# A change to a kernel

A Trainium2 kernel in raw Bass. Each change is traced through the code before it is run; then its result is given, and at the end why.

## The inputs

From the reference program:

~~~python
kernel_name = 'mk_decoder_postln_d2_seqx_r4_89a94b'
~~~

The reference program's inputs, by name, type and shape:

~~~text
x: float32 [8, 256, 512]
ctx_2048: float32 [8, 256, 512]
L0_attn_w_qkv: float32 [1536, 512]
L0_attn_w_out: float32 [512, 512]
L0_xattn_Wq: float32 [512, 512]
L0_xattn_bq: float32 [512]
L0_xattn_Wkv: float32 [512, 1024]
L0_xattn_bkv: float32 [1024]
L0_xattn_Wp: float32 [512, 512]
L0_xattn_bp: float32 [512]
L0_ffn_W0: float32 [2048, 512]
L0_ffn_bias0: float32 [2048]
L0_ffn_W1: float32 [512, 2048]
L0_ffn_bias1: float32 [512]
L1_attn_W_in: float32 [512, 1024]
L1_attn_conv_w: float32 [512, 512, 4]
L1_attn_conv_b: float32 [512]
L1_attn_W_x: float32 [512, 160]
L1_attn_W_dt: float32 [128, 512]
L1_attn_b_dt: float32 [512]
L1_attn_A_log: float32 [512, 16]
L1_attn_D: float32 [512]
L1_attn_W_out: float32 [512, 512]
L1_xattn_Wq: float32 [512, 512]
L1_xattn_Wg: float32 [512, 512]
L1_xattn_bg: float32 [512]
L1_xattn_Wkv: float32 [1024, 512]
L1_xattn_Wo: float32 [512, 512]
L1_ffn_gate: float32 [8, 512]
L1_ffn_expert_bias: float32 [8]
L1_ffn_w1: float32 [8, 256, 512]
L1_ffn_w2: float32 [8, 512, 256]
L1_ffn_w3: float32 [8, 256, 512]
L1_ffn_shared_w1: float32 [256, 512]
L1_ffn_shared_w2: float32 [512, 256]
L1_ffn_shared_w3: float32 [256, 512]
~~~

## The kernel

This version passes the check below. Parts that the changes do not touch are left out, as marked.

~~~python
from contextlib import ExitStack
import concourse.bass as bass
from concourse import mybir
F32 = mybir.dt.float32
F16 = mybir.dt.float16
BF16 = mybir.dt.bfloat16
F32R = mybir.dt.float32r
I32 = mybir.dt.int32
I16 = mybir.dt.int16
U8 = mybir.dt.uint8
ALU = mybir.AluOpType
ACT = mybir.ActivationFunctionType
AX = mybir.AxisListType
P = 128
B, S, D = 8, 256, 512
T = B * S
TT = T // P
TB = S // P
KD = D // P
H, HD = 16, 32
HQ = P // HD
EPS = 1e-5
SCALE = 1.0 / float(HD) ** 0.5
ROUND = 12582912.0
LN255 = 5.541263545158426
# ... lines 26 to 31 stand in the diff
    def __call__(self, ins):
        self.n += 1
        ins.then_inc(self.sem, 1)
        self.eng.wait_ge(self.sem, ONE + self.turn * self.per + self.n)
# ... lines 36 to 39 left out
        ins = v.bn_stats(ln.stats[:, t, :], y[:, t, :])
# ... lines 41 to 43 left out
def normalise_seen(v, chain, y, out, ln, n):
    for t in range(TB):
        ins = v.bn_aggr(ln.moments[:, t, :], ln.stats[:, t, :])
    chain(ins)
    v.tensor_scalar(ln.shifted[:, :], ln.moments[:, :, 1], EPS, None, ALU.add).then_inc(ln.shifted_ready, 1)
    v.wait_ge(ln.rstd_ready, ONE + n + 1)
    for t in range(TB):
        ins = v.tensor_scalar(out[:, t, :], y[:, t, :], ln.moments[:, t, 0:1], ln.rstd[:, t:t + 1],
                              ALU.subtract, ALU.mult)
    return ins
def inverse_root(g, ln, n):
    g.wait_ge(ln.shifted_ready, ONE + n + 1)
    g.tensor_tensor(ln.rstd[:, :], ln.shifted[:, :], ln.minus_half[:, :], ALU.pow).then_inc(ln.rstd_ready, 1)
# ... lines 57 to 59 left out
        self.moments = p.sb("moments", [P, TB, 2])
        self.shifted = p.sb("shifted", [P, TB])
        self.rstd = p.sb("rstd", [P, TB])
# ... lines 63 to 67 left out
def flat(a):
    return a.rearrange("p a b -> p (a b)")
# ... lines 70 to 78 left out
def to_features(pe, dst, w, at, xT, tiles=KD):
    for m in range(tiles):
        for c in range(KD):
            ins = pe.matmul(dst[:, m, :], w[:, c, at + m * P:at + (m + 1) * P], xT[:, c, :],
                            start=(c == 0), stop=(c == KD - 1))
    return ins
def to_tokens(pe, dst, xT, w, at=0, width=D, tiles=KD, first=True, last=True):
# ... lines 86 to 92 left out
def inverse_roots(g, ln, count=B):
# ... lines 94 to 106 left out
def both_stored(stored, count):
    def wait(eng):
        for s in (0, 1):
            eng.wait_ge(stored[s], ONE + 16 * count)
# ... lines 111 to 122 left out
    def sb(self, name, shape, dt=F32):
        return self.stack.enter_context(self.nc.sbuf_tensor(f"{self.name}_{name}", shape, dt, side=self.side))
    def sb_scratch(self, name, shape, dt=F32):
        return self.scratch.enter_context(self.nc.sbuf_tensor(f"{self.name}_{name}", shape, dt, side=self.side))
    def ps(self, name, shape, dt=F32):
        return self.stack.enter_context(self.nc.psum_tensor(f"{self.name}_{name}", shape, dt))
    def sem(self, name, start=ONE):
        self.sems.append(self.nc.alloc_semaphore(name=f"{self.name}_{name}"))
        if start:
            self.nc.gpsimd.sem_inc(self.sems[-1], start)
        return self.sems[-1]
# ... lines 134 to 139 left out
        for sem in self.sems:
# ... lines 141 to 143 left out
def tokens(dram, b):
    return dram.rearrange("(b t p) d -> p b t d", p=P, t=TB)[:, bass.ds(b, 1), :, :].rearrange("p b t d -> p (b t) d")
# ... lines 146 to 150 left out
def self_attention(nc, A, x_in, x_out, hold):
    K, V, Y, Q = range(4)
    TURNS = 3 * KD + TB
    with Phase(nc, "sa", "left") as p:
        y_out = p.sb("y_out", [P, TB, D])
        y = p.sb("y", [P, TB, D])
        ln = Norm(p)
        consts = p.sem("consts"); mask_loaded = p.sem("mask_loaded"); w_loaded = [p.sem(f"w_{name}_loaded") for name in "qkv"]; wo_loaded = p.sem("wo_loaded")
        x_loaded = p.sem("x_loaded"); res_loaded = p.sem("res_loaded"); stored = p.sem("stored")
        wide_full = [p.sem(f"wide_full{i}") for i in (0, 1)]; wide_free = [p.sem(f"wide_free{i}") for i in (0, 1)]
        sc_ps = p.sem("sc_ps"); sc_read = p.sem("sc_read")
        neg_ready = p.sem("neg_ready"); prob_ready = p.sem("prob_ready"); normed = p.sem("normed")
# ... lines 163 to 169 stand in the diff
            v.wait_ge(ln.stats_seen, ONE + 2 * n)
            v.sem_inc(v_waited, 1)
            for t in range(TB):
                ins = v.bn_aggr(ln.moments[:, t, :], ln.stats[:, t, :])
            ins.then_inc(chain_y, 1)
            v.wait_ge(chain_y, ONE + n)
            v.tensor_scalar(ln.shifted[:, :], ln.moments[:, :, 1], EPS, None, ALU.add).then_inc(ln.shifted_ready, 1)
            v.wait_ge(ln.rstd_ready, ONE + n)
            v.wait_ge(stored, ONE + 16 * (n - 1))
            for t in range(TB):
                ins = v.tensor_scalar(y_out[:, t, :], y[:, t, :], ln.moments[:, t, 0:1], ln.rstd[:, t:t + 1],
# ... lines 181 to 187 left out
        def late_sync(sp):
            sp.wait_ge(y_done, ONE + B)
            sp.dma_start(tokens(x_out, B - 1), y_out[:, :, :]).then_inc(stored, 16)
# ... lines 191 to 194 left out
        ident = p.sb("ident", [P, P])
# ... lines 196 to 202 left out
        prob = [p.sb(f"prob{j}", [P, HQ, 3 * P]) for j in range(KD)]
        probT = [p.sb(f"probT{i}", [P, HQ, P]) for i in range(3)]
        top = p.sb("top", [P, HQ, 2])
        neg = [p.sb(f"neg{s}", [P, HQ, 2]) for s in (0, 1)]
# ... lines 207 to 214 stand in the diff
        tp = p.ps("tp", [P, HQ, P])
        block = p.block()
        def run(eng, step):
# ... lines 218 to 241 left out
        def _(sp):
            sp.dma_start(ident[:, :], A["ident"]).then_inc(consts, 16)
            sp.dma_start(x[:, :, :], tokens(x_in, 0)).then_inc(x_loaded, 16)
# ... lines 245 to 248 left out
            def step(n, s, post, back, after, later):
                if post:
                    sp.wait_ge(y_done, ONE + n - 1)
                    sp.dma_start(y[:, :, :], tokens(x_in, n - 1)).then_inc(res_loaded, 16)
                if later and not (isinstance(n, int) and n + 3 >= B):
                    sp.wait_ge(tp_ps, ONE + turn(n, 1, 3) + 1)
                    sp.dma_start(x[:, :, :], tokens(x_in, n + 3)).then_inc(x_loaded, 16)
                if post and not (isinstance(n, int) and n == B):
                    sp.wait_ge(y_done, ONE + n)
                    sp.dma_start(tokens(x_out, n - 1), y_out[:, :, :]).then_inc(stored, 16)
                if isinstance(n, int) and n == B - 3:
                    ahead.fetch_values(sp)
                if isinstance(n, int) and n == B - 2:
                    ahead.fetch(sp)
                    sp.wait_ge(stored, ONE + 32)
                    ahead.fetch_inputs(sp)
            run(sp, step)
# ... lines 266 to 282 stand in the diff
            def step(n, s, post, back, after, later):
                def scores(n, s, j):
                    pe.wait_ge(sc_read, ONE + n * KD + j)
                    if j == 0:
                        pe.wait_ge(wide_free[1], ONE + uses(n - 1, K) + 1)
                    for at, q_at, k_at, width in ((0, 0, 0, P), (P, P, 0, S)):
                        for r in range(HQ):
                            rows = slice(r * HD, (r + 1) * HD)
                            ins = pe.matmul(sc[:, r, at:at + width], q[s][rows, j, q_at:q_at + P],
                                            k[s][rows, j, k_at:k_at + width], start=True, stop=True,
                                            tile_position=(r * HD, 0))
                    ins.then_inc(sc_ps, 1)
                def turned(j, i, src):
                    pe.wait_ge(tp_sb, ONE + turn(n, j, i))
                    for r in range(HQ):
                        ins = pe.transpose(tp[:, r, :], src(r), ident[:, :])
# ... lines 299 to 303 left out
                def values(j):
# ... lines 305 to 308 left out
                    for to, t, part, start, stop in ((0, 0, 0, True, True), (1, 0, 1, True, False), (1, 1, 2, False, True)):
                        for r in range(HQ):
                            rows = slice(r * HD, (r + 1) * HD)
# ... lines 312 to 351 left out
                for j, use in enumerate((K, V, Y, Q)):
# ... lines 353 to 375 left out
                    if j < TB:
                        if later:
                            if j == 0:
                                pe.wait_ge(x_loaded, ONE + 16 * (n + 3))
# ... lines 380 to 386 left out
        def _(act):
# ... lines 388 to 397 left out
            def step(n, s, post, back, after, later):
                def keep(use, i):
# ... lines 400 to 405 left out
                    act.activation(out, src, ACT.Copy).then_inc(wide_free[i], 1)
# ... lines 407 to 415 left out
                for j, use in enumerate((K, V, Y, Q)):
# ... lines 417 to 428 left out
                    if back:
# ... lines 430 to 432 left out
                        act.activation(oT[s][:, j, :], oT_psum[:, :], ACT.Copy).then_inc(oT_sb, 1)
# ... lines 434 to 508 left out
def cross_projections(nc, A, x_in, keep):
    MOVES = 1 + TB * H // 8
    with Phase(nc, "xp", "right") as p:
# ... lines 512 to 522 left out
        x_loaded = [p.sem(f"x_loaded{s}") for s in (0, 1)]
# ... lines 524 to 533 left out
        def fetch(sp):
            sp.dma_start(keep.ident[:, :], A["ident"]).then_inc(consts, 16)
# ... lines 536 to 538 left out
        def fetch_values(sp):
            sp.dma_start(b_v[:, :], A["L0_xattn_bkv"][D:2 * D].rearrange("(k p) -> p k", p=P),
                         allow_slow_non_contiguous=True).then_inc(b_v_loaded, 16)
# ... lines 542 to 544 left out
        def load_x(sp, n, s):
            sp.dma_start(x[s][:, :, :], tokens(x_in, n)).then_inc(x_loaded[s], 16)
        def load_c(sp, n, s):
            sp.dma_start(cT[s][:, :, :], tiled(A["ctxT"])[:, :, bass.ds(n * S, S)]).then_inc(c_loaded[s], 16)
# ... lines 549 to 607 left out
        def _(pe):
# ... lines 609 to 632 left out
            def step(n, s, has_move):
# ... lines 634 to 642 left out
                pe.wait_ge(x_loaded[s], ONE + (n - s) * 8 + 16)
# ... lines 644 to 671 left out
            for i in range(B):
# ... lines 673 to 676 left out
                for t in range(TB):
                    for m in range(KD):
                        at = (i * TB + t) * P
# ... lines 680 to 683 left out
        def _(act):
            act.wait_ge(consts, ONE + 48)
            act.activation(keep.ident_b[:, :], keep.ident[:, :], ACT.Copy).then_inc(ident_b_ready, 1)
# ... lines 687 to 699 left out
            def step(n, s, has_move):
# ... lines 701 to 705 left out
                act.activation(flat(xT[:, :, :]), flat(wide[0][:, :, :]), ACT.Copy).then_inc(xT_sb, 1)
# ... lines 707 to 717 left out
        def _(v):
# ... lines 719 to 721 left out
            def step(n, s, has_move):
# ... lines 723 to 741 left out
                into, at = (vT[0], n * S) if static else (vT[1], (n - B // 2) * S)
# ... lines 743 to 758 left out
            def quarter(i, m):
                at = i % 2 * 2 * S
# ... lines 761 to 801 left out
def cross_heads(nc, keep):
    with Phase(nc, "xh", "left") as p:
# ... lines 804 to 812 left out
        waited = p.sem("waited"); v_ready = p.sem("v_ready")
        loaded = [p.sem(f"loaded{s}") for s in range(SLOTS)]; sp_waited = p.sem("sp_waited")
        def load(sp, h, s):
            for a in range(3):
                rows = slice(a * HD, (a + 1) * HD)
# ... lines 818 to 878 left out
        def _(pe):
# ... lines 880 to 884 left out
            def score_to_see(h, s, t, k, fresh=False):
                out, at, n = look(t, k)
# ... lines 887 to 1020 left out
def cross_output(nc, A, x_in, x_out, keep):
    with Phase(nc, "xo", "right") as p:
        y_out = [p.sb(f"y_out{s}", [P, TB, D]) for s in (0, 1)]
        ln = Norm(p)
# ... lines 1025 to 1029 left out
        x_loaded = [p.sem(f"x_loaded{s}") for s in (0, 1)]
        stored = [p.sem(f"stored{s}") for s in (0, 1)]
# ... lines 1032 to 1161 left out
def gelu_ffn(nc, A, x_in, x_out, hold):
# ... lines 1163 to 1166 left out
    with Phase(nc, "gf", "left") as p:
        hold.conv_at = (nc.sbuf_base + 31) // 32 * 32
        w0 = [p.sb(f"w0_{i}", [P, KD, F], F32R) for i in (0, 1)]
        w1 = [[p.sb(f"w1_first{i}", [P, KF // 2, D], F32R) for i in (0, 1)]]
        y_out = p.sb("y_out", [P, 2, TB, D])
        ln = Norm(p)
        b0 = p.sb("b0", [P, KF])
        b1 = p.sb("b1", [P, D])
        ident = p.sb("ident", [P, P])
        x = [p.sb("x0", [P, TB, D])]
        whole = [p.sb_scratch(f"whole{i}", [P, CHUNK]) for i in (0, 1)]
# ... lines 1178 to 1181 left out
        x_loaded = [p.sem(f"x_loaded{s}") for s in (0, 1)]
        x_free = [p.sem(f"x_free{s}") for s in (0, 1)]
        stored = [p.sem(f"stored{s}") for s in (0, 1)]
        xT_ps = p.sem("xT_ps"); xT_half = p.sem("xT_half"); xT_sb = p.sem("xT_sb")
        hid_ps = p.sem("hid_ps"); hid_half = p.sem("hid_half"); hid_sb = p.sem("hid_sb")
        y_ps = p.sem("y_ps"); y_read = p.sem("y_read"); y_done = p.sem("y_done"); chain_v = p.sem("chain_v")
        chunks = [(A["W0T"], c) for c in range(KD)] + [(A["W1T"], c) for c in range(KD)]
# ... lines 1189 to 1192 left out
        def fetch(sp):
            sp.dma_start(ident[:, :], A["ident"]).then_inc(consts, 16)
            sp.dma_start(b1[:, :], over_partitions(A["L0_ffn_bias1"], D)).then_inc(consts, 16)
            sp.dma_start(b0[:, :], A["L0_ffn_bias0"].rearrange("(k p) -> p k", p=P),
                         allow_slow_non_contiguous=True).then_inc(consts, 16)
# ... lines 1198 to 1220 left out
        p.fetch, p.fetch_inputs, p.fetch_chunk, p.chunks = fetch, fetch_inputs, fetch_chunk, len(chunks)
# ... lines 1222 to 1241 left out
        p.sb("unused", [P, TB, D], F16)
# ... lines 1243 to 1387 left out
SUMMED = P + HQ
def state_space(nc, A, x_in, x_out, hold):
# ... lines 1390 to 1400 left out
    with Phase(nc, "ss", "right") as p:
# ... lines 1402 to 1404 left out
        ln = Norm(p)
        w_x = p.sb("w_x", [P, KD, DT + 2 * N])
        ident = p.sb("ident", [P, P])
# ... lines 1408 to 1415 left out
        x_loaded = p.sem("x_loaded"); res_loaded = p.sem("res_loaded"); stored = p.sem("stored")
# ... lines 1417 to 1424 left out
        def fetch(sp):
            sp.dma_start(ident[:, :], A["ident"]).then_inc(consts, 16)
            sp.dma_start(w_in[:, :, :], tiled(A["L1_attn_W_in"])).then_inc(w_loaded, 16)
            for tile, name in ((b_conv, "L1_attn_conv_b"), (b_dt, "L1_attn_b_dt"), (skip, "L1_attn_D")):
                sp.dma_start(tile[:, :], A[name].rearrange("(k p) -> p k", p=P),
                             allow_slow_non_contiguous=True).then_inc(consts, 16)
# ... lines 1431 to 1469 left out
        xs = [p.sb(f"xs{s}", [P, KD, S]) for s in (0, 1)]
# ... lines 1471 to 1482 left out
        hold.kv = [flat(a[:, :, :])[:, 0:KD * SUMMED] for a in (delta[0], du[0])]
# ... lines 1484 to 1508 left out
        def place(s, j):
# ... lines 1510 to 1568 left out
        def _(pe):
            pe.wait_ge(consts, ONE + 80)
            pe.wait_ge(w_loaded, ONE + 16)
            def step(q, s, post, back, mid, front):
# ... lines 1573 to 1763 left out
                def results(t):
# ... lines 1765 to 1811 left out
        def _(act):
            act.wait_ge(consts, ONE + 80)
            act.activation(flat(a[:, :, :]), flat(a[:, :, :]), ACT.Exp).then_inc(a_exp, 1)
            def step(q, s, post, back, mid, front):
# ... lines 1816 to 1843 left out
                def early_keep(b, j, last_j):
                    at = (KD - 1) * SUMMED
                    copy(hold.kv[b][:, 0:at], wait_filled(act, q, s, j)[:, 0:at], j)
                    copy(hold.kv[b][:, at:], wait_filled(act, q, s, last_j)[:, 0:SUMMED], last_j)
                def early_features(t, j):
                    src = wait_filled(act, q, s, j)
                    act.activation(early_exp[:, t, :], src[:, :], ACT.Relu, scale=-1.0)
                    act.activation(early_relu[:, t, :], src[:, :], ACT.Relu).then_inc(freed[place(s, j)], 1)
                    wait_read(act, q, s, j)
                    act.activation(early_exp[:, t, :], early_exp[:, t, :], ACT.Exp, scale=-1.0).then_inc(keys_ready, 1)
                for k in range(N):
                    if k == 2 and mid:
# ... lines 1856 to 1861 left out
                        convolved(src, (0, 1)).then_inc(freed[place(1 - s, CONV_A)], 1)
                    if k == 6:
                        if mid:
                            convolved(wait_filled(act, q, s, CONV_B), (2, 3)).then_inc(freed[place(s, CONV_B)], 1)
# ... lines 1866 to 1909 left out
                    if k == 10 and mid:
                        for i in (0, 1):
# ... lines 1912 to 1918 left out
                            ins.then_inc(freed[place(s, Z + i)], 1)
                        wait_read(act, q, s, Z + 1)
                        act.activation(flat(soft[:, :, :]), flat(soft[:, :, :]), ACT.Exp, scale=-1.0).then_inc(exp_z, 1)
                        act.wait_ge(exp_z, ONE + n + 2)
                        act.activation(flat(soft[:, :, :]), flat(soft[:, :, :]), ACT.Ln, bias=1.0).then_inc(ln_z, 1)
# ... lines 1924 to 1940 left out
                    if k == 14 and mid:
                        for t in range(TB):
                            src = wait_filled(act, q, s, GATE + t)
                            act.activation(gate[1 - s][:, t, :], src[:, :], ACT.Silu).then_inc(freed[place(s, GATE + t)], 1)
# ... lines 1945 to 1993 left out
        def _(v):
# ... lines 1995 to 1999 left out
            ins.then_inc(padded, 1)
            v.wait_ge(a_exp, ONE + 1)
            v.tensor_scalar(flat(a[:, :, :]), flat(a[:, :, :]), -1.0, None, ALU.mult).then_inc(a_ready, 1)
            def step(q, s, post, back, mid, front):
                n = q * 2 + s
                static = isinstance(q, int)
                def scan(k):
# ... lines 2007 to 2009 left out
                    v.tensor_tensor_scan(flat(state[k % RING][:, :, :]), flat(decay[k % RING][:, :, :]),
                                         flat(state[k % RING][:, :, :]), 0.0, ALU.mult, ALU.add).then_inc(scanned, 1)
# ... lines 2012 to 2021 left out
                for k in range(N):
# ... lines 2023 to 2029 left out
                    if k in (8, 10) and post:
# ... lines 2031 to 2034 left out
                        v.tensor_tensor(y[:, t, :], src[:, :], y[:, t, :], ALU.add).then_inc(freed[place(s, j)], 1)
# ... lines 2036 to 2050 left out
def linear_attention(nc, A, x_in, x_out, hold):
    SMALL = 1e-6
    with Phase(nc, "la", "left") as p:
        assert (nc.sbuf_base + 31) // 32 * 32 == hold.conv_at
        p.sb("under_w_conv", [P, KD * KD * D])
        ln = Norm(p)
        ident = p.sb("ident", [P, P])
        mask = p.sb("mask", [P, SUMMED])
        consts = p.sem("consts"); w_loaded = p.sem("w_loaded"); kv_loaded = p.sem("kv_loaded"); ones_set = p.sem("ones_set")
        x_loaded = [p.sem(f"x_loaded{s}") for s in (0, 1)]
        c_loaded = [p.sem(f"c_loaded{s}") for s in (0, 1)]
        x_free = [p.sem(f"x_free{s}") for s in (0, 1)]
        stored = [p.sem(f"stored{s}") for s in (0, 1)]
# ... lines 2064 to 2068 left out
        oT_ps = p.sem("oT_ps"); oT_sb = p.sem("oT_sb"); y_ps = p.sem("y_ps"); y_read = p.sem("y_read"); y_done = p.sem("y_done")
# ... lines 2070 to 2079 left out
        def load_c(sp, n, s):
            sp.dma_start(cT[s][:, :, :], tiled(A["ctxT"])[:, :, bass.ds(n * S, S)]).then_inc(c_loaded[s], 16)
        def load_x(sp, n, s):
            sp.dma_start(x[s][:, :, :], tokens(x_in, n)).then_inc(x_loaded[s], 16)
        def fetch(sp):
            sp.dma_start(ident[:, :], A["ident"]).then_inc(consts, 16)
# ... lines 2086 to 2094 left out
        def late_vector(v):
            last = Chain(v, chain_y, 3, B - 1)
            last.n = 1
            normalise(v, last, y, y_out[1], ln, B - 1).then_inc(y_done, 1)
# ... lines 2099 to 2101 left out
        def late_sync(sp):
            sp.wait_ge(y_done, ONE + B)
            sp.dma_start(tokens(x_out, B - 1), y_out[1][:, :, :]).then_inc(stored[1], 16)
# ... lines 2105 to 2110 left out
        y_out = [p.sb(f"y_out{s}", [P, TB, D]) for s in (0, 1)]
# ... lines 2112 to 2134 left out
        def _(sp):
# ... lines 2136 to 2150 left out
            for n in range(B - 1):
# ... lines 2152 to 2154 left out
                if n == B - 2:
                    ahead.fetch(sp)
                    for s in (0, 1):
                        sp.wait_ge(stored[s], ONE + 16)
                    ahead.fetch_inputs(sp)
                sp.wait_ge(y_done, ONE + n + 1)
                sp.dma_start(tokens(x_out, n), y_out[n % 2][:, :, :]).then_inc(stored[n % 2], 16)
# ... lines 2162 to 2168 left out
        def _(pe):
            pe.wait_ge(consts, ONE + 64)
            pe.wait_ge(ones_set, ONE + 1)
            def step(n, s, has_y, back, keys):
                if keys:
# ... lines 2174 to 2177 left out
                    to_tokens(pe, w[1], cT[s], w_kv, at=D).then_inc(v_ps, 1)
                if isinstance(n, int) and n == 0:
                    pe.wait_ge(w_loaded, ONE + 48)
                if has_y:
                    pe.wait_ge(o_sb, ONE + n)
                    transpose_tokens(pe, as_features(w[2]), o, ident).then_inc(oT_ps, 1)
                if back:
                    pe.wait_ge(x_loaded[s], ONE + (n - s) * 8 + 16)
# ... lines 2186 to 2188 left out
                    transpose_tokens(pe, as_features(w[0]), x[s], ident).then_inc(xT_ps, 1)
                if has_y:
                    pe.wait_ge(oT_sb, ONE + n)
                    to_tokens(pe, w[2], oT, w_o).then_inc(y_ps, 1)
                if back:
                    pe.wait_ge(xT_sb, ONE + n + 1)
                    to_features(pe, as_features(w[0]), w_q, 0, xT).then_inc(q_ps, 1)
# ... lines 2196 to 2218 left out
        def _(act):
            def step(n, s, has_y, back, keys):
                if keys:
# ... lines 2222 to 2224 left out
                    act.activation(val[:, :, 0:P], flat(w[1][:, :, :]).rearrange("p (k d) -> p k d", d=P),
                                   ACT.Copy).then_inc(v_sb, 1)
                if has_y:
                    act.wait_ge(oT_ps, ONE + n)
                    act.activation(flat(oT[:, :, :]), flat(w[2][:, :, :]), ACT.Copy).then_inc(oT_sb, 1)
                if back:
                    act.wait_ge(xT_ps, ONE + n + 1)
                    act.activation(flat(xT[:, :, :]), flat(w[0][:, :, :]), ACT.Copy).then_inc(xT_sb, 1)
# ... lines 2233 to 2235 left out
                    act.activation(flat(g[:, :, :]), flat(g[:, :, :]), ACT.Tanh, scale=0.5).then_inc(g_sb, 1)
# ... lines 2237 to 2239 left out
        def _(v):
# ... lines 2241 to 2243 left out
            def step(n, s, has_y, back, keys):
                chain = Chain(v, chain_v, 3, n)
                def feature_map(turn, at, ps_ready, src, dst, ready):
                    v.wait_ge(ps_ready, ONE + at + 1)
                    v.tensor_scalar(low[:, :], flat(src[:, :, :]), 0.0, None, ALU.min).then_inc(low_ready, 1)
# ... lines 2249 to 2251 left out
                    v.wait_ge(ready, ONE + at + 1)
                if keys:
                    feature_map(n * 2 - EARLY, n - EARLY, k_ps, w[0], k, k_sb)
                if has_y:
                    last = Chain(v, chain_y, 3, n - 1)
                    v.wait_ge(y_ps, ONE + n)
# ... lines 2258 to 2260 left out
                    v.wait_ge(stored[1 - s], ONE + (n - 1 - (1 - s)) * 8)
                    if back:
                        normalise(v, last, y, y_out[1 - s], ln, n - 1).then_inc(y_done, 1)
                        last.end()
                if back:
# ... lines 2266 to 2290 left out
                                          each_head(by_heads[:, :, KD - 1, :], TB), ALU.mult))
                    v.wait_ge(g_sb, ONE + n + 1)
                    v.scalar_tensor_tensor(flat(o[:, :, :]), flat(g[:, :, :]), 1.0, flat(o[:, :, :]),
# ... lines 2294 to 2300 stand in the diff
    REGION = T
# ... lines 2302 to 2308 stand in the diff
    U32 = mybir.dt.uint32
    with Phase(nc, "ex", "right") as p:
        ln = Norm(p)
        w1 = p.sb("w1", [P, E * KD, HID], BF16)
        w3 = p.sb("w3", [P, E * KD, HID], BF16)
        w2 = p.sb("w2", [P, E * KH, D], BF16)
        s1 = p.sb("s1", [P, KD, HID])
        s3 = p.sb("s3", [P, KD, HID])
        s2 = p.sb("s2", [P, KH, D])
        router = p.sb("router", [P, KD, E])
        bias = p.sb("bias", [P, E])
        order = p.sb("order", [P, E])
        ident = p.sb("ident", [P, P])
        below = p.sb("below", [P, P])
# ... lines 2323 to 2338 stand in the diff
            sp.dma_start(x[n % SLOTS_X][:, :, :], tokens(x_in, n)).then_inc(x_loaded[n % SLOTS_X], 16)
        def fetch_experts(g):
            for tile, name in ((w1, "w1T"), (w3, "w3T"), (w2, "w2T")):
                g.dma_start(tile[:, :, :], tiled(A[name])).then_inc(e_loaded, 16)
        def fetch(sp):
            sp.dma_start(ident[:, :], A["ident"]).then_inc(consts, 16)
            sp.dma_start(order[:, :], A["order"]).then_inc(consts, 16)
            sp.dma_start(bias[:, :], over_partitions(A["L1_ffn_expert_bias"], E)).then_inc(consts, 16)
# ... lines 2347 to 2355 left out
        x += [p.sb(f"x{s}", [P, TB, D]) for s in range(2, SLOTS_X)]
# ... lines 2357 to 2359 left out
        one = p.sb("one", [P, E])
        base = p.sb("base", [P, E])
        numbers = p.sb("numbers", [P, BLOCKS])
        score = [p.sb(f"score{s}", [P, TB, E]) for s in (0, 1)]
        left = p.sb("left", [P, TB, E])
        same = p.sb("same", [P, TB, E])
        best = p.sb("best", [P, TB])
        pick = p.sb("pick", [P, B, 2, TB, E])
        both = p.sb("both", [P, B, TB, E], BF16)
        before = p.sb("before", [P, TT + 1, E], BF16)
        rank = p.sb("rank", [P, TB, E])
        part = p.sb("part", [P, 2, TB, E])
# ... lines 2372 to 2379 stand in the diff
        past = p.sb("past", [P, BLOCKS, E])
        expert = p.sb("expert", [P, BLOCKS])
        skipped = p.sb("skipped", [P, BLOCKS])
        digits = p.sb("digits", [P, WORDS, PER_WORD])
        powers = p.sb("powers", [P, WORDS, PER_WORD])
        word = p.sb("word", [P, WORDS])
        rows_at = p.sb("rows_at", [P, BLOCKS], I32)
        experts_at = p.sb("experts_at", [P, WORDS], I32)
# ... lines 2388 to 2402 stand in the diff
        xin = [p.ps(f"xin{i}", [P, D]) for i in range(TB)]
        logits, counts = y_psum[:, 0, 0:TB * E], y_psum[:, 0, 0:E]
# ... lines 2405 to 2411 stand in the diff
        @block.sync
        def _(sp):
            behind.late_sync(sp)
            behind.finish(sp)
            for n in range(2, B):
                if n >= SLOTS_X:
                    sp.wait_ge(xT_ps, ONE + n - SLOTS_X + 1)
                    sp.wait_ge(xs_ready, ONE + n - SLOTS_X + 1)
                load_x(sp, n)
            sp.wait_ge(tab_ready, ONE + 1)
            def load_rows(j):
# ... lines 2423 to 2473 stand in the diff
            g.wait_ge(e_loaded, 48)
        @block.tensor
        def _(pe):
            pe.wait_ge(consts, ONE + 80)
            def turn_input(n):
                pe.wait_ge(x_loaded[n % SLOTS_X], ONE + 16 * (n // SLOTS_X + 1))
                pe.wait_ge(xT_sb, ONE + n)
                for t, bank in enumerate(xin):
                    for c in range(KD):
                        ins = pe.transpose(bank[:, c * P:(c + 1) * P], x[n % SLOTS_X][:, t, c * P:(c + 1) * P], ident[:, :])
                ins.then_inc(xT_ps, 1)
            def route(n):
                pe.wait_ge(xT_sb, ONE + n + 1)
                pe.wait_ge(r_exp, ONE + n)
                for t in range(TB):
                    for c in range(KD):
                        ins = pe.matmul(logits[:, t * E:(t + 1) * E], xT[n][:, c, t * P:(t + 1) * P],
                                        router[:, c, :], start=(c == 0), stop=(c == KD - 1))
                ins.then_inc(r_ps, 1)
            def count_earlier(n):
# ... lines 2494 to 2498 left out
                for t in range(TB):
                    out = ranks[n == B - 1][:, t * E:(t + 1) * E]
# ... lines 2501 to 2503 left out
            def expand_shared(n):
                if n >= 2:
                    pe.wait_ge(hid_ready, ONE + n - 1)
                to_features(pe, up1[n % 2], s1, 0, xT[n], KH)
                to_features(pe, up3[n % 2], s3, 0, xT[n], KH).then_inc(up_ps, 1)
            def load_experts():
                pe.wait_ge(tab_ready, ONE + 1)
                return [pe.value_load(experts_at[0:1, i:i + 1], min_val=0, max_val=E ** PER_WORD - 1) for i in range(WORDS)]
# ... lines 2512 to 2523 stand in the diff
                if j >= 1:
                    pe.wait_ge(oe_ready, ONE + j)
                by_expert = w2[:, :, :].rearrange("p (e k) n -> p e k n", e=E)[:, bass.ds(e, 1), :, :]\
                    .rearrange("p e k n -> p (e k) n")
                for t in range(TB):
                    for k in range(KH):
                        ins = pe.matmul(y_psum[:, t, :], hid[j % 2][:, k, t * P:(t + 1) * P], by_expert[:, k, :],
                                        start=(k == 0), stop=(k == KH - 1))
                ins.then_inc(down, 1)
            def add_shared(n):
                if n == 0:
                    pe.wait_ge(oe_ready, ONE + BLOCKS)
                elif n < PAIRS:
                    pe.wait_ge(hid_ready, ONE + B + BLOCKS)
                else:
                    pe.wait_ge(y_done, ONE + n - PAIRS + 1)
                for t in range(TB):
                    out = sums[n % PAIRS][t]
                    for c in range(KD):
                        pe.matmul(out[:, c * P:(c + 1) * P], xT[n][:, c, t * P:(t + 1) * P], ident[:, :],
                                  is_transpose=True, start=(c == 0), stop=False, skip_group_check=True)
                    for k in range(KH):
# ... lines 2546 to 2552 stand in the diff
                                        stop=(i == 1), skip_group_check=True)
                ins.then_inc(y_ps, 1)
            for n in (0, 1):
# ... lines 2556 to 2592 left out
            for n in range(B):
                add_results(n)
                if n >= 1 and n + PAIRS - 1 < B:
                    add_shared(n + PAIRS - 1)
        @block.scalar
        def _(act):
            act.wait_ge(consts, ONE + 80)
            def front(n):
                act.wait_ge(xT_ps, ONE + n + 1)
                for t, bank in enumerate(xin):
                    ins = act.activation(xT[n][:, :, t * P:(t + 1) * P], bank[:, :].rearrange("p (a c) -> p a c", c=P),
                                         ACT.Copy)
                ins.then_inc(xT_sb, 1)
            def odds(n):
                act.wait_ge(r_ps, ONE + n + 1)
                if n >= 2:
                    act.wait_ge(placed, ONE + n - 1)
                act.activation(flat(score[n % 2][:, :, :]), logits, ACT.Exp, scale=-1.0).then_inc(r_exp, 1)
# ... lines 2611 to 2620 stand in the diff
                act.wait_ge(up_ps, ONE + n + 1)
                if n >= 2:
                    act.wait_ge(hid_ready, ONE + n - 1)
                act.activation(flat(shared1[n % 2][:, :, :]), flat(up1[n % 2][:, :, :]), ACT.Silu).then_inc(act_ready, 1)
            def gate(j):
                act.wait_ge(up_ps, ONE + B + j + 1)
                if j >= 2:
                    act.wait_ge(hid_ready, ONE + B + j - 1)
                act.activation(flat(act1[j % 2][:, :, :]), flat(up1[j % 2][:, :, :]), ACT.Silu).then_inc(act_ready, 1)
# ... lines 2630 to 2654 left out
        def _(v):
# ... lines 2656 to 2666 left out
            v.tensor_scalar(base[:, :], order[:, :], -float(REGION), float(E * REGION), ALU.mult, ALU.add).then_inc(made, 1)
# ... lines 2668 to 2735 left out
            def take(j):
                v.wait_ge(down, ONE + j + 1)
                if j >= 3:
                    v.wait_ge(oe_sent[j % 3], 16 * TB * (j // 3))
                v.tensor_copy(oe[j % 3][:, :, :], y_psum[:, :, :]).then_inc(oe_ready, 1)
            def normal(n):
                chain = Chain(v, chain_y, 2, n)
                v.wait_ge(y_ps, ONE + n + 1)
                for t in range(TB):
                    ins = v.bn_stats(ln.stats[:, t, :], sums[n % PAIRS][t])
                chain(ins)
                for t in range(TB):
# ... lines 2748 to 2758 stand in the diff
            choose(0)
            behind.late_vector(v)
            choose(1)
            multiply_shared(0)
# ... lines 2763 to 2776 left out
            for j in range(BLOCKS):
# ... lines 2778 to 2780 left out
            take(BLOCKS - 1)
            for n in range(B):
                normal(n)
def decoder(nc, A, out):
    keep, hold = Phase(nc, "xa", "right"), Phase(nc, "hold", "right")
    keep.ident = keep.sb("ident", [P, P])
    keep.ident_b = keep.sb("ident_b", [P, P], BF16)
    keep.q_scale = keep.sb("q_scale", [P, TT, H])
    keep.v_scale = keep.sb("v_scale", [P, KD])
    keep.qT = nc.dram_tensor("xa_qT", [D, T], BF16, kind="Internal").ap()
    keep.kT = nc.dram_tensor("xa_kT", [H, 3 * HD, T], BF16, kind="Internal").ap()
# ... lines 2792 to 2803 stand in the diff
            phases[i - 2].zero()
        if i == 4:
            keep.close()
# ... lines 2807 to 2812 left out
    hold.close()
    nc.all_engine_barrier()
    for p in phases[-2:] + [hold]:
# ... lines 2816 to 2841 left out
        "order": np.tile(np.arange(8, 0, -1, dtype=np.float32), (P, 1)),
# ... lines 2843 to 2845 left out
def kernel(**inputs):
# ... lines 2847 to 2851 left out
    A = {k[3:]: nc.dram_tensor(k, a.shape, mybir.dt.from_np(a.dtype), kind="ExternalInput").ap()
# ... lines 2853 to 2855 left out
    result = run_bass_kernel_spmd(nc, [arrays], core_ids=[0])
    return result.results[0]["out"].reshape(B, S, D)
~~~

## The check

Each version is built for the chip and then run in the instruction-level simulator with its race detector on. The run must end, and the outputs must be finite and agree with the reference within bounds. A version can fail by a data race, a semaphore race, a deadlock, NaN or inf, wrong values, a read of memory that it has not written, or a refusal by the build. The simulator fills memory that was never written with NaN and refuses most reads of bytes that still belong to an earlier tile.

## Change 1, to the kernel above

~~~diff
--- before.py
+++ after.py
@@ -26,6 +26,8 @@
 NEG = -1e30
 ONE = 1
 EXPERT_ROWS = (8 + 1) * T
+UNUSED = 8
+ROW = 512 + 32
 class Chain:
     def __init__(self, eng, sem, per=0, turn=0):
         self.eng, self.sem, self.per, self.turn, self.n = eng, sem, per, turn, 0
@@ -163,7 +165,7 @@
         tp_ps = p.sem("tp_ps"); tp_sb = p.sem("tp_sb")
         oT_ps = p.sem("oT_ps"); oT_sb = p.sem("oT_sb"); y_done = p.sem("y_done")
         chain_s = p.sem("chain_s"); chain_n = p.sem("chain_n"); chain_y = p.sem("chain_y"); v_waited = p.sem("v_waited")
-        zeros_set = p.sem("zeros_set")
+        unused_set = p.sem("unused_set")
         def finish(eng):
             eng.wait_ge(stored, ONE + 16 * B)
         def shifted(v, n):
@@ -207,8 +209,7 @@
         total = [p.sb(f"total{s}", [P, HQ, 2]) for s in (0, 1)]
         inv = p.sb("inv", [P, HQ, 2])
         oT = [p.sb(f"oT{s}", [P, KD, S]) for s in (0, 1)]
-        zeros = p.sb("zeros", [P, 4096], BF16)
-        unused = p.sb("unused", [P, EXPERT_ROWS // P], mybir.dt.int32)
+        unused = p.sb("unused", [P, UNUSED, ROW], BF16)
         oT_psum = p.ps("oT_psum", [P, S])
         wide = [p.ps(f"wide{i}", [P, D]) for i in (0, 1)]
         sc = p.ps("sc", [P, HQ, D])
@@ -266,17 +267,18 @@
         @block.gpsimd
         def _(g):
             g.memset(ln.minus_half[:, :], -0.5).then_inc(ln.half_set, 1)
-            g.memset(zeros[:, :], 0.0).then_inc(zeros_set, 1)
-            g.iota(unused[:, :], [[1, unused.shape[-1]]], base=2 * T, channel_multiplier=unused.shape[-1]).then_inc(zeros_set, 1)
+            g.memset(unused[:, :, :], 0.0).then_inc(unused_set, 1)
             g.wait_ge(ln.half_set, ONE + 1)
-            g.wait_ge(zeros_set, ONE + 2)
-            g.dma_start(hold.names_in.rearrange("(p r) o -> p (r o)", p=P), unused[:, :].bitcast(hold.names_in.dtype)).then_inc(hold.zeroed, 16)
-            chunks = hold.rows_in.rearrange("(p r) d -> p (r d)", p=P).rearrange("p (c n) -> p c n", n=zeros.shape[-1])
+            g.wait_ge(unused_set, ONE + 1)
+            g.iota(unused[:, :, D:D + 2].bitcast(mybir.dt.int32)[:, :, 0], [[1, UNUSED]], base=2 * T, channel_multiplier=UNUSED)\
+                .then_inc(unused_set, 1)
+            g.wait_ge(unused_set, ONE + 2)
+            chunks = hold.rows_in.rearrange("(p r) d -> p (r d)", p=P).rearrange("p (c n) -> p c n", n=UNUSED * ROW)
             for n in range(B - 1):
                 inverse_root(g, ln, n)
                 for c in range(3 * n, min(3 * n + 3, chunks.shape[1])):
-                    g.dma_start(chunks[:, c, :], zeros[:, :]).then_inc(hold.zeroed, 16)
-            g.wait_ge(hold.zeroed, 16 * (chunks.shape[1] + 1))
+                    g.dma_start(chunks[:, c, :], flat(unused[:, :, :])).then_inc(hold.zeroed, 16)
+            g.wait_ge(hold.zeroed, 16 * chunks.shape[1])
         @block.tensor
         def _(pe):
             pe.wait_ge(consts, ONE + 16)
@@ -2294,7 +2296,7 @@
                                            ALU.add, ALU.mult).then_inc(o_sb, 1)
                     chain.end()
             steps(v, step)
-def experts(nc, A, x_in, x_out, rows_in, names_in):
+def experts(nc, A, x_in, x_out, rows_in):
     E = 8
     HID = 256
     KH = HID // P
@@ -2302,7 +2304,7 @@
     BLOCKS = 2 * T // S + E - 1
     SLOTS_X = 5
     PAIRS = 4
-    NAMES = 4
+    NAME = slice(D, D + 2)
     PER_WORD = 8
     WORDS = -(-BLOCKS // PER_WORD)
     I32 = mybir.dt.int32
@@ -2323,16 +2325,16 @@
         x = [p.sb(f"x{s}", [P, TB, D]) for s in (0, 1)]
         consts = p.sem("consts"); s_loaded = p.sem("s_loaded"); e_loaded = p.sem("e_loaded", start=0)
         x_loaded = [p.sem(f"x_loaded{s}") for s in range(SLOTS_X)]
-        stored = [p.sem(f"stored{s}") for s in (0, 1)]
+        stored = p.sem("stored")
         made = p.sem("made"); xT_ps = p.sem("xT_ps"); xT_sb = p.sem("xT_sb"); r_ps = p.sem("r_ps"); r_exp = p.sem("r_exp")
         chosen = p.sem("chosen"); cum_ps = p.sem("cum_ps"); placed = p.sem("placed"); xs_ready = p.sem("xs_ready")
         scattered = [p.sem(f"scattered{s}", start=0) for s in (0, 1)]
         count_ps = p.sem("count_ps"); tab_ready = p.sem("tab_ready")
-        row_loaded = [p.sem(f"row_loaded{i}") for i in range(3)]
+        block_loaded = [p.sem(f"block_loaded{i}") for i in range(4)]
         up_ps = p.sem("up_ps"); act_ready = p.sem("act_ready"); hid_ready = p.sem("hid_ready"); down = p.sem("down")
-        name_loaded = [p.sem(f"name_loaded{i}") for i in range(NAMES)]; named = p.sem("named")
+        padded = p.sem("padded"); named = p.sem("named")
         oe_ready = p.sem("oe_ready"); oe_sent = [p.sem(f"oe_sent{i}", start=0) for i in range(3)]
-        got = [p.sem(f"got{i}") for i in range(PAIRS)]
+        got = [p.sem(f"got{n}") for n in range(B)]
         y_ps = p.sem("y_ps"); y_done = p.sem("y_done")
         chain_c = p.sem("chain_c"); chain_r = p.sem("chain_r"); chain_p = p.sem("chain_p"); chain_t = p.sem("chain_t"); chain_y = p.sem("chain_y")
         def load_x(sp, n):
@@ -2372,8 +2374,7 @@
         weight = [p.sb(f"weight{s}", [P, 2, TB]) for s in (0, 1)]
         place_f = p.sb("place_f", [P, B, 2, TB])
         place = p.sb("place", [P, B, 2, TB], U32)
-        names = p.sb("names", [P, B, 2, TB], U32)
-        name = [p.sb(f"name{i}", [P, TB], U32) for i in range(NAMES)]
+        name = p.sb("name", [P, BLOCKS, TB, 2], BF16)
         blocks = p.sb("blocks", [P, E])
         blocks_i = p.sb("blocks_i", [P, E], I32)
         ends = p.sb("ends", [P, E])
@@ -2388,15 +2389,16 @@
         xT = [p.sb(f"xT{n}", [P, KD, S]) for n in range(B)]
         shared1 = [p.sb(f"shared1_{i}", [P, KH, S]) for i in (0, 1)]
         shared = [p.sb(f"shared{n}", [P, KH, S]) for n in range(B)]
-        xs = [p.sb(f"xs{s}", [P, 2, TB, D], BF16) for s in (0, 1)]
-        rowT = [p.sb(f"rowT{i}", [P, KD, S], BF16) for i in range(3)]
+        xs = [p.sb(f"xs{s}", [P, 2, TB, ROW], BF16) for s in (0, 1)]
+        rowT = [p.sb(f"rowT{i}", [P, KD, S], BF16) for i in range(4)]
         act1 = [p.sb(f"act1_{i}", [P, KH, S], BF16) for i in (0, 1)]
         hid = [p.sb(f"hid{i}", [P, KH, S], BF16) for i in (0, 1)]
         oe = [p.sb(f"oe{i}", [P, TB, D], BF16) for i in range(3)]
         result = [flat(t[:, :, :]).bitcast(BF16).rearrange("p (t n) -> p t n", t=TB) for t in x]
-        result += [t[:, :, :, :].rearrange("p i t d -> p (i t d)").rearrange("p (t n) -> p t n", t=TB) for t in xs]
+        result += [t[:, :, :, :].rearrange("p i t d -> p (i t d)")[:, 0:2 * TB * D].rearrange("p (t n) -> p t n", t=TB)
+                   for t in xs]
         result.append(p.sb("result7", [P, TB, 2 * D], BF16)[:, :, :])
-        y_out = [p.sb(f"y_out{s}", [P, TB, D]) for s in (0, 1)]
+        y_out = [t.rearrange("p t n -> p (t n)").bitcast(ident.dtype).rearrange("p (t d) -> p t d", t=TB) for t in result]
         y_psum = p.ps("y_psum", [P, TB, D])
         up1 = [p.ps(f"up1_{i}", [P, KH, S]) for i in (0, 1)]
         up3 = [p.ps(f"up3_{i}", [P, KH, S]) for i in (0, 1)]
@@ -2405,7 +2407,7 @@
         ranks = [y_psum[:, 1, 0:TB * E], xin[1][:, 0:TB * E]]
         sums = [[y_psum[:, 0, :], y_psum[:, 1, :]]] + [[flat(u[i][:, :, :]) for i in (0, 1)] for u in (up1, up3)]
         sums.append([bank[:, :] for bank in xin])
-        results = nc.dram_tensor("ex_results", [2 * T + (E + 1) * REGION, D], BF16, kind="Internal").ap()
+        results = nc.dram_tensor("ex_results", [2 * T + UNUSED * P, D], BF16, kind="Internal").ap()
         block = p.block()
         def block_rows(dram, at):
             return dram[bass.ds(at, S), :].rearrange("(t p) d -> p t d", p=P)
@@ -2423,51 +2425,50 @@
                 at = sp.value_load(rows_at[0:1, j:j + 1], min_val=0, max_val=EXPERT_ROWS - S)
                 if j == 0:
                     for s in (0, 1):
-                        sp.wait_ge(scattered[s], 16 * 4 * TB * B // 2)
-                if j >= 3:
-                    sp.wait_ge(up_ps, ONE + B + j - 2)
-                sp.dma_start_transpose(rowT[j % 3][:, :, :], rows_in[bass.ds(at, S), :]).then_inc(row_loaded[j % 3], 16)
-                if j >= NAMES:
-                    sp.wait_ge(oe_sent[(j - NAMES) % 3], 16 * TB * ((j - NAMES) // 3 + 1))
-                sp.dma_start(name[j % NAMES][:, :], names_in[bass.ds(at, S), :].rearrange("(t p) o -> p (t o)", p=P),
-                             allow_slow_non_contiguous=True).then_inc(name_loaded[j % NAMES], 16)
+                        sp.wait_ge(scattered[s], 16 * 2 * TB * B // 2)
+                if j >= 4:
+                    sp.wait_ge(up_ps, ONE + B + j - 3)
+                rows = rows_in[bass.ds(at, S), :]
+                sp.dma_start(name[:, j, :, :], rows[:, NAME].rearrange("(t p) o -> p t o", p=P),
+                             allow_slow_non_contiguous=True).then_inc(block_loaded[j % 4], 16)
+                sp.dma_start_transpose(rowT[j % 4][:, :, :], rows[:, 0:D]).then_inc(block_loaded[j % 4], 16)
             for j in range(BLOCKS):
                 load_rows(j)
             for i in range(3):
                 sp.wait_ge(oe_sent[i], 16 * TB * ((BLOCKS - 1 - i) // 3 + 1))
             for n in range(B):
-                if n >= PAIRS:
-                    sp.wait_ge(y_ps, ONE + n - PAIRS + 1)
                 sp.dma_start(result[n], results[n * 2 * S:(n + 1) * 2 * S, :]
-                             .rearrange("(t p c) d -> p t (c d)", p=P, c=2)).then_inc(got[n % PAIRS], 16)
+                             .rearrange("(t p c) d -> p t (c d)", p=P, c=2)).then_inc(got[n], 16)
             for n in range(B):
                 sp.wait_ge(y_done, ONE + n + 1)
-                sp.dma_start(tokens(x_out, n), y_out[n % 2][:, :, :]).then_inc(stored[n % 2], 16)
-            for s in (0, 1):
-                sp.wait_ge(stored[s], ONE + 16 * (B // 2))
+                sp.dma_start(tokens(x_out, n), y_out[n][:, :, :]).then_inc(stored, 16)
+            sp.wait_ge(stored, ONE + 16 * B)
         @block.gpsimd
         def _(g):
             behind.late_pool(g)
             g.memset(ln.minus_half[:, :], -0.5).then_inc(ln.half_set, 1)
-            g.iota(names[:, :, :, :].bitcast(I32), [[2 * S, B], [1, 2], [2 * P, TB]], base=0, channel_multiplier=2).then_inc(named, 1)
+            g.wait_ge(x_loaded[2], ONE + 16)
+            for s in (0, 1):
+                g.memset(xs[s][:, :, :, D:ROW], 0.0).then_inc(padded, 1)
             g.wait_ge(ln.half_set, ONE + 1)
-            g.wait_ge(named, ONE + 1)
+            g.wait_ge(padded, ONE + 2)
             for n in range(B):
+                if n >= 2:
+                    g.wait_ge(scattered[n % 2], 16 * 2 * TB * (n // 2))
+                g.iota(xs[n % 2][:, :, :, NAME].bitcast(I32)[:, :, :, 0], [[1, 2], [2 * P, TB]], base=2 * S * n,
+                       channel_multiplier=2).then_inc(named, 1)
+                g.wait_ge(named, ONE + n + 1)
                 g.wait_ge(placed, ONE + n + 1)
                 g.wait_ge(xs_ready, ONE + n + 1)
                 for i in (0, 1):
                     for t in range(TB):
                         g.indirect_dma_start(rows_in, bass.IndirectOffsetOnAxis(ap=place[:, n, i, t:t + 1], axis=0),
                                              xs[n % 2][:, i, t, :], None).then_inc(scattered[n % 2], 16)
-                for i in (0, 1):
-                    for t in range(TB):
-                        g.indirect_dma_start(names_in, bass.IndirectOffsetOnAxis(ap=place[:, n, i, t:t + 1], axis=0),
-                                             names[:, n, i, t:t + 1], None).then_inc(scattered[n % 2], 16)
             for j in range(BLOCKS):
-                g.wait_ge(name_loaded[j % NAMES], ONE + 16 * (j // NAMES + 1))
+                g.wait_ge(block_loaded[j % 4], ONE + 32 * (j // 4 + 1))
                 g.wait_ge(oe_ready, ONE + j + 1)
                 for t in range(TB):
-                    g.indirect_dma_start(results, bass.IndirectOffsetOnAxis(ap=name[j % NAMES][:, t:t + 1], axis=0),
+                    g.indirect_dma_start(results, bass.IndirectOffsetOnAxis(ap=name[:, j, t, :].bitcast(U32), axis=0),
                                          oe[j % 3][:, t, :], None).then_inc(oe_sent[j % 3], 16)
             for n in range(B):
                 inverse_root(g, ln, n)
@@ -2512,12 +2513,12 @@
             def expert(j):
                 return pe.snap((words[j // PER_WORD] >> (3 * (j % PER_WORD))) & (E - 1), min_val=0, max_val=E - 1)
             def expand(j, e):
-                pe.wait_ge(row_loaded[j % 3], ONE + 16 * (j // 3 + 1))
+                pe.wait_ge(block_loaded[j % 4], ONE + 32 * (j // 4 + 1))
                 pe.wait_ge(hid_ready, ONE + B + j - 1)
                 for dst, w in ((up1[j % 2], w1), (up3[j % 2], w3)):
                     by_expert = w[:, :, :].rearrange("p (e k) n -> p e k n", e=E)[:, bass.ds(e, 1), :, :]\
                         .rearrange("p e k n -> p (e k) n")
-                    ins = to_features(pe, dst, by_expert, 0, rowT[j % 3], KH)
+                    ins = to_features(pe, dst, by_expert, 0, rowT[j % 4], KH)
                 ins.then_inc(up_ps, 1)
             def contract(j, e):
                 pe.wait_ge(hid_ready, ONE + B + j + 1)
@@ -2546,7 +2547,7 @@
                         pe.matmul(out, shared[n][:, k, t * P:(t + 1) * P], s2[:, k, :], start=False, stop=False,
                                   skip_group_check=True)
             def add_results(n):
-                pe.wait_ge(got[n % PAIRS], ONE + 16 * (n // PAIRS + 1))
+                pe.wait_ge(got[n], ONE + 16)
                 for t in range(TB):
                     for i in (0, 1):
                         ins = pe.matmul(sums[n % PAIRS][t], ident_b[:, :], result[n][:, t, i * D:(i + 1) * D], start=False,
@@ -2611,10 +2612,10 @@
             def scale(n):
                 act.wait_ge(placed, ONE + n + 1)
                 if n >= 2:
-                    act.wait_ge(scattered[n % 2], 16 * 4 * TB * (n // 2))
+                    act.wait_ge(scattered[n % 2], 16 * 2 * TB * (n // 2))
                 for i in (0, 1):
                     for t in range(TB):
-                        ins = act.activation(xs[n % 2][:, i, t, :], x[n % SLOTS_X][:, t, :], ACT.Copy,
+                        ins = act.activation(xs[n % 2][:, i, t, 0:D], x[n % SLOTS_X][:, t, :], ACT.Copy,
                                              scale=weight[n % 2][:, i, t:t + 1])
                 ins.then_inc(xs_ready, 1)
             def gate_shared(n):
@@ -2748,11 +2749,9 @@
                     ins = v.bn_aggr(ln.moments[:, t, :], ln.stats[:, t, :])
                 chain(ins)
                 v.tensor_scalar(ln.shifted[:, :], ln.moments[:, :, 1], EPS, None, ALU.add).then_inc(ln.shifted_ready, 1)
-                if n >= 2:
-                    v.wait_ge(stored[n % 2], ONE + 16 * (n // 2))
                 v.wait_ge(ln.rstd_ready, ONE + n + 1)
                 for t in range(TB):
-                    ins = v.tensor_scalar(y_out[n % 2][:, t, :], sums[n % PAIRS][t], ln.moments[:, t, 0:1], ln.rstd[:, t:t + 1],
+                    ins = v.tensor_scalar(y_out[n][:, t, :], sums[n % PAIRS][t], ln.moments[:, t, 0:1], ln.rstd[:, t:t + 1],
                                           ALU.subtract, ALU.mult)
                 ins.then_inc(y_done, 1)
                 chain.end()
@@ -2792,12 +2791,11 @@
     after = [nc.dram_tensor(f"x_after_{name}", [T, D], F32, kind="Internal").ap()
              for name in ("self_attention", "cross_attention", "gelu_ffn", "state_space", "linear_attention")]
     hold.zeroed = hold.sem("zeroed", start=0)
-    hold.rows_in = nc.dram_tensor("ex_rows_in", [EXPERT_ROWS, D], BF16, kind="Internal").ap()
-    hold.names_in = nc.dram_tensor("ex_names_in", [EXPERT_ROWS, 1], mybir.dt.uint32, kind="Internal").ap()
+    hold.rows_in = nc.dram_tensor("ex_rows_in", [EXPERT_ROWS, ROW], BF16, kind="Internal").ap()
     stages = [self_attention(nc, A, A["x"], after[0], hold), cross_projections(nc, A, after[0], keep), cross_heads(nc, keep),
               cross_output(nc, A, after[0], after[1], keep), gelu_ffn(nc, A, after[1], after[2], hold),
               state_space(nc, A, after[2], after[3], hold), linear_attention(nc, A, after[3], after[4], hold),
-              experts(nc, A, after[4], out, hold.rows_in, hold.names_in)]
+              experts(nc, A, after[4], out, hold.rows_in)]
     phases = [next(stages[0])]
     for i, stage in enumerate(stages):
         if i >= 2:
~~~

### Trace

1. Hunks in order.
 - `UNUSED = 8`, `ROW = 544` are new.
 - self_attention: `zeros_set` becomes `unused_set`; the tiles `zeros` and int32 `unused` become `unused [P, 8, 544]` BF16. The pool block does a memset, an iota into columns 512:514, then chunk DMAs into `rows_in`.
 - experts: `names_in` is gone; `NAME = slice(512, 514)`. `stored` becomes one semaphore, `row_loaded` and `name_loaded` become four `block_loaded`, `got` becomes eight, `padded` is new.
 - `names` is gone and `name` is `[P, 23, 2, 2]` BF16. `xs` rows are 544 wide, `rowT` has four slots, and `y_out` aliases `result`. `results` shrinks to 4096 + 1024 rows.
 - sync, pool, PE `expand`/`add_results`, ACT `scale` and vector `normal` follow. In decoder, `rows_in` is `[18432, 544]`.

2. Prefill. 18432/128 = 144 rows per partition; chunks of 8 rows give 18. The loop issues c = 0..2 at n=0, 9..11 at n=3, 15..17 at n=5 and none at n=6. `g.wait_ge(hold.zeroed, 16 * chunks.shape[1])` is 288 = 18*16. The memset is awaited at ONE+1 before the iota, and the iota at ONE+2 before any DMA. The tile is 8704 B, against 8192 + 576 before. Every row gets zeros and a name before the pool queue proceeds.

3. Name values. A prefilled row 144p + 8c + s holds 4096 + 8p + s, at most 4096 + 1016 + 7 = 5119, inside 5120 rows. A real row holds 512n + i + 256t + 2p, which is the order of `"(t p c) d -> p t (c d)"`; the last is 3584 + 1 + 256 + 254 = 4095. Bounds and layout hold. The int32 views start at byte 1024 of 1088-byte rows, so they are 4-byte aligned.

4. `xs` on the pool queue. Could the pad memset hit bytes of the earlier phase? `g.wait_ge(x_loaded[2], ONE + 16)` precedes it, and sync issues `load_x(sp, 2)` only after `behind.finish(sp)`. The next load on that semaphore is n=7, behind `xs_ready` for n=2, which itself needs the scatters of n=0 on this queue, so it cannot fill the count early. `behind.late_pool(g)` stands before the wait, so no cycle appears with late_vector.

5. Name iota against scatters and ACT. At n=2 it waits `scattered[0]` ≥ 64; n=0 posts four DMAs of 16. At n=6 the count is 192. ACT writes 0:D, the iota writes 512:514 and the memset wrote 512:544, awaited through `padded` ONE+2. `named` is awaited before the scatter. Sync waits 16*2*2*4 = 256 per semaphore, and four passes give 4*64 = 256.

6. `block_loaded`. Two DMAs add 32 and both PE and pool wait ONE + 32*(j//4+1). Can j=4's increments meet the wait for j=0? They are issued after `up_ps` ONE+B+1, hence after PE saw both DMAs of block 0. So a value of ONE+32 always means block 0. `rowT[j % 4]` is freed by that same wait, and `name` has a column per block, so dropping the `oe_sent` wait there loses nothing. For j=22 the threshold is ONE+192: six blocks (2, 6, ..., 22) times 32.

7. The transpose reads `rows[:, 0:D]` at a pitch of 1088 bytes, 2-byte dtype, 256 rows, into SBUF. The constraints the Trainium skill lists for the crossbar path (2-byte, multiples of 16, SBUF 32-byte alignment) are met: `rowT` itself is 2048 B per slot. It does not say whether a pitched DRAM source is refused; this stays a small build risk.

8. Final stage. Removed waits: `y_ps` before result loads 4..7, and `stored` in `normal`. `got[n]` is now private, so the loads need only their buffers free. x[4] was last read before its xs scatter; xs was last read by scatters that sync awaited at j=0. `y_out[n]` overwrites `result[n]` (4096 B each) after `y_ps` ONE+n+1, which follows `add_results(n)`, the only reader. The store follows `y_done`; the last wait is ONE+128 for eight stores. All of it is ordered.

9. Space. `y_out` gives back 8192 B, `rowT` takes 2048 and `xs` 512, so the phase shrinks.

10. Result scatters. Formerly the name of an unfilled row was 4096 + its row number, different for every row. Now the name repeats every 8 rows within a 144-row stretch. There are 23 blocks of 256 rows = 5888 for 4096 assignments, so 1792 block rows are padding onto at most 1024 names. Are repeated names in flight together? In
 `for t in range(TB): g.indirect_dma_start(results, ... name[:, j, t, :] ...)`
 nothing waits between t=0 and t=1, and block j+1 waits only `block_loaded` and `oe_ready`. `take` holds back on `oe_sent` only from j to j+3.

11. A concrete case: a last block of an expert with 100 real rows at block start 256. Rows 356..511 are padding; t=0 covers up to 383 and t=1 from 384. Rows 288..431 belong to p=2, so rows 356..383 and 384..431 both carry names 4096+16..4096+23. Both DMAs write those eight rows. Any wholly skipped block does likewise in both halves unless its 128-row boundary falls on a multiple of 144. How skipped blocks are placed is in left-out lines, but the pigeonhole holds anyway.

12. Does the shared queue order them? The Trainium skill says two DMAs through one engine or queue are not ordered in their writes, and that only the completion semaphore orders them. `oe_sent` is not awaited between them. Within one DMA the same name also repeats; the skill says one writer lands, and these rows are never read: sync reads only `n * 2 * S:(n + 1) * 2 * S`, up to row 4096. So values stay right, but two unordered DRAM writes to the same bytes exist where the earlier version had none.

13. Weighing. Counts, aliases and semaphores all close. What remains is the write-write overlap on the spare rows of `results`, met at the first partly filled block whose padding spans both halves, or between neighbouring skipped blocks. Whether the detector resolves indirect rows finely enough to report it is the uncertainty; the earlier scatters in flight to disjoint rows of one tensor passed. The pitched transpose is a lesser risk. The forecast is a data race on `results`, with little confidence over a pass.

Verdict before the run: it fails with a data race (chance of passing: 45 in 100).

### Result

The version failed with a data race.

~~~text
RaceCondition: Single-core race (core 0)
WRITE(ex_results) without proper synchronization with prior op WRITE(ex_results) that updates ex_oe_sent1 to 16, but this WRITE only waited on ex_oe_sent1 >= 0 since its last clear or decrement (9 increments before that are not counted). Both are SDMA packets (numbered per (queue, engine) ring, over the whole run, in the order their producers registered them): prior is packet #55 on SWDGE queue 0 (qPoolDynamic) engine 14; current is packets on SWDGE queue 0 (qPoolDynamic) engines 0,2,4,6 (#56 on engine 0): one is a single packet on engine 14 and the other is sprayed over several engines, of wh [cut]
Prior Instruction I-29474 :  PL DMACopy out=[dt.bfloat16@ex_results_set:[[512, 5120], [1, 512]]] in=[dt.bfloat16@ex_oe1_set:[[1024, 128], [1, 512]], dt.uint32@ex_name_set+2:[[46, 128], [1, 1]], R[Pool_last_index_29472]] queue=qPoolDynamic mode=Copy oob_is_err=True cce_op=AluOpType.bypass single_packet=False ant_dge_precooked=False  update:S[ex_oe_sent1]+=16
Current Instruction I-29477 :  PL DMACopy out=[dt.bfloat16@ex_results_set:[[512, 5120], [1, 512]]] in=[dt.bfloat16@ex_oe1_set+512:[[1024, 128], [1, 512]], dt.uint32@ex_name_set+3:[[46, 128], [1, 1]], R[Pool_last_index_29475]] queue=qPoolDynamic mode=Copy oob_is_err=True cce_op=AluOpType.bypass single_packet=False ant_dge_precooked=False  update:S[ex_oe_sent1]+=16
~~~

## Trying a fix

Steps 10 to 12 found this. `I-29474` and `I-29477` are the t=0 and t=1 scatters of block 1 (`ex_name_set+2`, `+3`), both on `ex_oe_sent1`, on engine 14 against 0,2,4,6, hitting shared spare names. The repair gives every prefilled row its own name.

~~~diff
--- before.py
+++ after.py
@@ -271,11 +271,13 @@
             g.wait_ge(ln.half_set, ONE + 1)
             g.wait_ge(unused_set, ONE + 1)
-            g.iota(unused[:, :, D:D + 2].bitcast(mybir.dt.int32)[:, :, 0], [[1, UNUSED]], base=2 * T, channel_multiplier=UNUSED)\
-                .then_inc(unused_set, 1)
-            g.wait_ge(unused_set, ONE + 2)
             chunks = hold.rows_in.rearrange("(p r) d -> p (r d)", p=P).rearrange("p (c n) -> p c n", n=UNUSED * ROW)
             for n in range(B - 1):
                 inverse_root(g, ln, n)
                 for c in range(3 * n, min(3 * n + 3, chunks.shape[1])):
+                    if c >= 1:
+                        g.wait_ge(hold.zeroed, 16 * c)
+                    g.iota(unused[:, :, D:D + 2].bitcast(mybir.dt.int32)[:, :, 0], [[1, UNUSED]], base=2 * T + UNUSED * c,
+                           channel_multiplier=EXPERT_ROWS // P).then_inc(unused_set, 1)
+                    g.wait_ge(unused_set, ONE + c + 2)
                     g.dma_start(chunks[:, c, :], flat(unused[:, :, :])).then_inc(hold.zeroed, 16)
             g.wait_ge(hold.zeroed, 16 * chunks.shape[1])
@@ -2408,5 +2410,5 @@
         sums = [[y_psum[:, 0, :], y_psum[:, 1, :]]] + [[flat(u[i][:, :, :]) for i in (0, 1)] for u in (up1, up3)]
         sums.append([bank[:, :] for bank in xin])
-        results = nc.dram_tensor("ex_results", [2 * T + UNUSED * P, D], BF16, kind="Internal").ap()
+        results = nc.dram_tensor("ex_results", [2 * T + EXPERT_ROWS, D], BF16, kind="Internal").ap()
         block = p.block()
         def block_rows(dram, at):
~~~

Row 144p + 8c + s now carries 4096 plus its own number, at most 22527 in 22528 result rows, so scatters of different rows cannot meet. Each iota waits for the chunk DMA that read the tile before it, and each DMA for its iota; the final 288 still closes. SBUF is unchanged. The remaining risk is a later fault hidden by this one, in the four-slot loads or the `y_out` aliases, which the trace found ordered. Chance of passing: 85 in 100.

The patched version passed the check.

By the patch's iota every prefilled name, also within one scatter, leads to its own row. The run found no race between the scatters any more, and the four-slot loads and the `y_out` aliases pass with it; the patched version was not run on a chip. Own names are not the only repair: waits on the `oe_sent` semaphores between scatters that share a name would also order those DMAs, though not the repeats inside one scatter. The patch cures the fault. It gives up the smaller `results` (22528 rows instead of 5120) and the overlap of the chunk DMAs, each of which now waits for the one before, because one tile is renamed for every chunk.

## Why change 1 failed

The DMA page of the Trainium skill gives the rule: DMAs on one queue are not ordered in their writes, and nothing orders them across engines, so only a wait on the completion semaphore does. Before the change no such wait was needed, because the iota into `unused`, which a DMA copied into `names_in`, gave every spare row its own number, and `results` had a row for each.

On a chip (not run) the output would survive: sync reads only `results[n * 2 * S:(n + 1) * 2 * S, :]`, below row 4096, and the shared rows lie above.

The trace in hindsight. The forecast of a data race was right. Steps 10 to 12 decided it and hold: names that repeat every eight rows, no wait between t=0 and t=1, no write order on the queue.

Step 11's pigeonhole shows only that names repeat, not that the repeats are in flight together; the 144-row example carries that. The placement of skipped blocks rested on left-out lines. The result settles the doubt whether the detector follows indirect rows. The pitched transpose, the other doubt, stands unchanged in the patched version, so build and simulator accept it.

To carry over. When a change alters how dummy destinations for an indirect scatter are generated or shrinks their area, list the index each spare row gets and check that scatters in flight together never share one, even for rows nobody reads.
